# A change to a kernel

A Trainium2 kernel in raw Bass. Each change is traced through the code before it is run; then its result is given, and at the end why.

## The inputs

From the reference program:

~~~python
kernel_name = 'mk_conv_seq_d4_conv_nchw64_578b1a'
~~~

The reference program's inputs, by name, type and shape:

~~~text
x: float32 [4, 64, 64, 64]
L0_conv_dwh_w: float32 [64, 1, 3, 1]
L0_conv_dwh_b: float32 [64]
L0_conv_dww_w: float32 [64, 1, 1, 3]
L0_conv_dww_b: float32 [64]
L0_conv_conv_w: float32 [64, 64, 1, 1]
L0_conv_conv_b: float32 [64]
L0_conv_bn_g: float32 [64]
L0_conv_bn_b: float32 [64]
L0_conv_bn_m: float32 [64]
L0_conv_bn_v: float32 [64]
L0_conv_ln_g: float32 [64]
L0_conv_ln_b: float32 [64]
L0_conv_in_proj_w: float32 [256, 64]
L0_conv_convd_w: float32 [128, 1, 4]
L0_conv_convd_b: float32 [128]
L0_conv_x_proj_w: float32 [36, 128]
L0_conv_dt_proj_w: float32 [128, 4]
L0_conv_dt_proj_b: float32 [128]
L0_conv_A_log: float32 [128, 16]
L0_conv_Dp: float32 [128]
L0_conv_out_proj_w: float32 [64, 128]
L1_conv_hd_w: float32 [96, 64]
L1_conv_hm_in_w: float32 [384, 96]
L1_conv_hm_conv_w: float32 [192, 1, 4]
L1_conv_hm_conv_b: float32 [192]
L1_conv_hm_xproj_w: float32 [198, 192]
L1_conv_hm_dproj_w: float32 [192, 6]
L1_conv_hm_dproj_b: float32 [192]
L1_conv_hm_A_log: float32 [192, 96]
L1_conv_hm_D: float32 [192]
L1_conv_hm_out_w: float32 [96, 192]
L1_conv_hu_w: float32 [64, 96]
L1_conv_hn_gamma: float32 [64]
L1_conv_hn_beta: float32 [64]
L1_conv_hn_mean: float32 [64]
L1_conv_hn_var: float32 [64]
L1_conv_wd_w: float32 [96, 64]
L1_conv_wm_in_w: float32 [384, 96]
L1_conv_wm_conv_w: float32 [192, 1, 4]
L1_conv_wm_conv_b: float32 [192]
L1_conv_wm_xproj_w: float32 [198, 192]
L1_conv_wm_dproj_w: float32 [192, 6]
L1_conv_wm_dproj_b: float32 [192]
L1_conv_wm_A_log: float32 [192, 96]
L1_conv_wm_D: float32 [192]
L1_conv_wm_out_w: float32 [96, 192]
L1_conv_wu_w: float32 [64, 96]
L1_conv_wn_gamma: float32 [64]
L1_conv_wn_beta: float32 [64]
L1_conv_wn_mean: float32 [64]
L1_conv_wn_var: float32 [64]
L2_conv_w1: float32 [32, 64, 3, 3]
L2_conv_b1: float32 [32]
L2_conv_w2: float32 [9, 32, 1, 1]
L2_conv_b2: float32 [9]
L3_conv_in_proj_w: float32 [256, 64]
L3_conv_conv_w: float32 [128, 4]
L3_conv_conv_b: float32 [128]
L3_conv_x_proj_w: float32 [36, 128]
L3_conv_dt_proj_w: float32 [128, 4]
L3_conv_dt_proj_b: float32 [128]
L3_conv_A_log: float32 [128, 16]
L3_conv_D: float32 [128]
L3_conv_out_proj_w: float32 [64, 128]
L3_conv_proj_w: float32 [64, 64]
L3_conv_proj_b: float32 [64]
L3_conv_ln_g: float32 [64]
L3_conv_ln_b: float32 [64]
~~~

## The kernel

This version passes the check below. Parts that the changes do not touch are left out, as marked.

~~~python
from contextlib import ExitStack
import numpy as np
import concourse.bass as bass
from concourse import mybir
F32 = mybir.dt.float32
BF16 = mybir.dt.bfloat16
ALU = mybir.AluOpType
ACT = mybir.ActivationFunctionType
AX_X = mybir.AxisListType.X
B, C, H, W = 4, 64, 64, 64
L = H * W
NT = B * L
TOK = 512
# ... lines 14 to 21 left out
D = 128
NS = 16
RANK = 4
DX = 192
NX = 96
# ... lines 27 to 31 left out
TB = 2 * SEQ
# ... lines 33 to 38 left out
def phase_conv_norm(nc, sem, ident_in, w, x, seq_s, hn_s):
    with ExitStack() as ctx:
        def sb(name, shape):
            return ctx.enter_context(nc.sbuf_tensor("a_" + name, shape, F32))
        def ps(name, shape):
            return ctx.enter_context(nc.psum_tensor("a_" + name, shape, F32))
# ... lines 45 to 51 left out
        center = sb("center", [128, 128])
        mean = sb("mean", [128, 128])
        ident = sb("ident", [128, 128])
        scale = sb("scale", [128, 1])
# ... lines 56 to 64 left out
        pc = ps("pc", [128, TOK])
        pm = ps("pm", [128, TOK])
        pv = ps("pv", [128, TOK])
        pb = ps("pb", [128, 512])
        DWH_B, DWW_B, CONV_B, BN_G, BN_B, BN_M, BN_V, LN_G, LN_B, TH, TW = 0, 1, 2, 3, 4, 5, 6, 7, 8, 9, 12
        s_in, s_img = sem("a_loaded"), sem("a_image_loaded")
        s_pad, s_dve = sem("a_padded"), sem("a_dve_step")
        s_bias, s_lnv = sem("a_bias"), sem("a_bn_rsqrt")
        s_conv, s_seq, s_mean, s_sq = sem("a_conv"), sem("a_seq"), sem("a_centered"), sem("a_squares")
        s_var, s_rstd, s_hn, s_out = sem("a_var"), sem("a_rstd"), sem("a_hn"), sem("a_stored")
        s_ln = sem("a_act_step")
        PREP = 12
        with nc.Block() as block:
# ... lines 78 to 112 left out
            def _(dve):
                k = [0]
                def step(ins):
                    k[0] += 1
                    ins.then_inc(s_dve, 1)
# ... lines 118 to 133 left out
                for g in range(2):
# ... lines 135 to 137 left out
                    for n in range(5):
                        last = v.tensor_scalar(tapw[q, n, q], convT[q, :], taps[q, n:n + 1], None, ALU.mult)
# ... lines 140 to 147 left out
                step(v.tensor_tensor(tmp[:, 0:1], tmp[:, 0:1], scale[:], ALU.mult))
# ... lines 149 to 157 left out
            def _(act):
# ... lines 159 to 163 left out
                a.activation(tmp[:, 1:2], tmp[:, 1:2], ACT.Exp, scale=-0.5).then_inc(s_lnv, 1)
                act.wait_ge(s_dve, PREP)
                with act.Fori(0, HT) as i:
                    act.wait_ge(s_conv, i + 1)
                    act.wait_ge(s_out, i * 96 + 16 * B)
                    a.activation(seq[:], pc[:], ACT.Relu, bias=shift[:], scale=scale[:]).then_inc(s_seq, 1)
# ... lines 170 to 174 left out
                    a.activation(rstd[:], rstd[:], ACT.Exp, scale=-0.5).then_inc(s_rstd, 1)
            @block.tensor
            def _(pe):
                t = nc.tensor
                pe.wait_ge(s_dve, 7)
                t.matmul(pb[:, 0:1], plain[:], sumb[:], start=True, stop=True).then_inc(s_bias, 1)
                pe.wait_ge(s_img, 16 * B)
                with pe.Fori(0, 2) as b2:
                    with pe.Fori(0, TPB) as rb:
# ... lines 184 to 186 left out
                        for n, (dr, dc) in enumerate([(0, 0), (-1, 0), (1, 0), (0, -1), (0, 1)]):
                            mm = t.matmul(pc[:], tapw[:, n, :], xp[:, bass.ds(r + 1 + dr, ROWS), 1 + dc:1 + dc + W],
# ... lines 189 to 191 left out
                        t.matmul(pm[:], center[:], seq[:], start=True, stop=True).then_inc(s_mean, 1)
                        pe.wait_ge(s_sq, i + 1)
                        t.matmul(pv[:], mean[:], sq[:], start=True, stop=True).then_inc(s_var, 1)
def phase_mamba(nc, sem, ident_in, tag, w, u_s, res_s, out_s, reset, final):
    with ExitStack() as ctx:
        def sb(name, shape, dtype=F32):
            return ctx.enter_context(nc.sbuf_tensor(tag + name, shape, dtype))
        def ps(name, shape):
            return ctx.enter_context(nc.psum_tensor(tag + name, shape, F32))
        GV, LAG = 8, 4
        UB = 4
        ident = sb("ident", [128, 128])
        inT = sb("inT", [128, 2 * D])
        cols = sb("cols", [D, 3 + NS])
        CB, DTB, DP, AL = 0, 1, 2, 3
        xpT = sb("xpT", [D, RANK + 2 * NS])
        xpr = sb("xpr", [RANK, D])
        dtT = sb("dtT", [RANK, D])
        outT = sb("outT", [D, C])
        taprow = sb("taprow", [128, 2, D])
        tapw = sb("tapw", [128, 2, D])
        gatew = sb("gatew", [C, D])
        wdt = sb("wdt", [D, D])
        wbc = sb("wbc", [D, 4, 2 * NS])
        sel = sb("sel", [128, 2 * NS, 128], BF16)
        diag_d = sb("diag_d", [D, D])
        amat = sb("amat", [D, NS])
        cbh = sb("cbh", [D, 1])
        keep = sb("keep", [D, TILES])
        eps = sb("eps", [128, 1])
        mark = sb("mark", [1, 8])
        ocols = sb("ocols", [C, 3])
        opw = sb("opw", [C, D])
        pw = sb("pw", [C, C])
        center = sb("center", [C, C])
        mean = sb("mean", [C, 128])
        pjc = sb("pjc", [C, C])
        half = sb("half", [C, 3])
        u = sb("u", [128, 2, SLOT])
        res = sb("res", [C, 2, TOK])
        th = sb("th", [D, TOK])
        tg = sb("tg", [D, TOK])
        v0 = sb("v0", [D, TOK])
        xc = sb("xc", [D, TOK])
        sp = sb("softplus", [D, TOK])
        rest = sb("rest", [128, TOK])
        bc = sb("bc", [128, 2, TOK], BF16)
        gate = sb("gate", [D, 2, TOK])
# ... lines 240 to 246 stand in the diff
        st = sb("st", [D, NS])
        yz = sb("yz", [D, TOK])
        n1 = sb("n1", [C, TOK])
        n2 = sb("n2", [C, TOK])
        n3 = sb("n3", [C, TOK])
# ... lines 252 to 260 stand in the diff
        s_ready, s_done, s_out = sem(tag + "ready"), sem(tag + "tile_done"), sem(tag + "stored")
        s_xz, s_tanh, s_v, s_xc, s_gate = (sem(tag + n) for n in ("in_proj", "tanh", "conv", "xc", "gate"))
        s_rows, s_dtp, s_hi, s_rest, s_mid, s_bc = (sem(tag + n) for n in ("bc_rows", "dt_pre", "bc_high", "bc_rest",
                                                                          "bc_middle", "bc_split"))
        s_act, s_sp, s_dt, s_dx = (sem(tag + n) for n in ("act_step", "softplus", "dt", "dx"))
        s_bb, s_cb, s_a, s_c = (sem(tag + n) for n in ("b_bcast", "c_bcast", "decay", "c_copied"))
        s_b, s_h, s_g, s_y = (sem(tag + n) for n in ("dbx", "states", "c_times_h", "y_added"))
        s_st, s_yz, s_o = (sem(tag + n) for n in ("state_kept", "gated", "out_proj"))
        s_sq, s_var, s_rs, s_pn, s_tn = (sem(tag + n) for n in ("squares", "var", "rstd", "normed", "silu_tanh"))
# ... lines 270 to 276 left out
        with nc.Block() as block:
            @block.sync
            def _(sync):
# ... lines 280 to 285 left out
                if final:
                    loads += [(ocols[:], w["ocols"]), (opw[:], w["opw"]), (pw[:], w["pw"])]
# ... lines 288 to 312 left out
            def _(dve):
                v = nc.vector
                k = [0]
                def step(ins):
                    k[0] += 1
                    ins.then_inc(s_prep, 1)
                    dve.wait_ge(s_prep, k[0])
                v.memset(st[:], 0.0)
                v.memset(keep[:], 1.0)
                v.memset(sel[:], 0.0)
# ... lines 323 to 328 left out
                v.tensor_scalar(gatew[:], inT[0:C, D:2 * D], 0.5, None, ALU.mult)
                step(v.tensor_scalar(taprow[:], taprow[:], 0.5, None, ALU.mult))
                for n in range(2):
                    v.tensor_tensor(tapw[:, n, :], inT[:, 0:D], taprow[:, n, :], ALU.mult)
                v.tensor_scalar(cbh[:], cols[:, CB:CB + 1], 0.5, None, ALU.mult)
                v.tensor_scalar(diag_d[:], ident[:], cols[:, DP:DP + 1], None, ALU.mult)
                for n in range(3):
                    v.tensor_copy(wbc[:, n, :], xpT[:, RANK:RANK + 2 * NS])
                    r = slice(2 * NS * n, 2 * NS * (n + 1))
                    v.tensor_copy(sel[r], ident[r, r].unsqueeze(2).broadcast_to([2 * NS, 2 * NS, 128]))
                dve.wait_ge(s_wps, 1)
                v.tensor_copy(wdt[:], pf[:, 0:D])
                dve.wait_ge(s_aexp, 1)
                step(v.tensor_scalar(amat[:], amat[:], -1.0, None, ALU.mult))
# ... lines 343 to 349 stand in the diff
                    step(v.tensor_copy(outT[:], pb[:, 0, 0:C]))
                for m, (s, n) in enumerate([(s_b, 2), (s_c, 2), (s_h, UB), (s_g, UB), (s_y, GV), (s_out, 16), (s_ready, 1)]):
                    v.memset(mark[:, m:m + 1], 0.0).then_inc(s, n)
# ... lines 353 to 360 left out
                def remainder(T, tp):
                    dve.wait_ge(s_hi, T + 1)
                    v.tensor_tensor(rest[:], pf[:], bc[:, tp], ALU.subtract).then_inc(s_rest, 1)
                def low(T, tp):
                    dve.wait_ge(s_mid, T + 1)
                    v.tensor_tensor(bc[32:64, tp], rest[32:64], bc[32:64, tp], ALU.subtract).then_inc(s_bc, 1)
                def steps(T, tp):
# ... lines 368 to 370 left out
                    v.tensor_tensor(dx[:, tp], dt[:, tp], xc[:], ALU.mult).then_inc(s_dx, 1)
                def gated(T, tp):
                    dve.wait_ge(s_y, (T + 1) * NS + GV)
# ... lines 374 to 381 left out
                def norm(T):
# ... lines 383 to 385 left out
                    v.tensor_scalar(n1[:], n3[:], half[:, 1:2], half[:, 2:3], ALU.mult, ALU.add).then_inc(s_pn, 1)
# ... lines 387 to 390 left out
                    dve.wait_ge(s_out, 16 * T + 16)
                    residual_ready(T, tp)
                    v.tensor_tensor(ot[:], n3[:], res[:, tp], ALU.add).then_inc(s_done, 1)
# ... lines 394 to 406 stand in the diff
                remainder(0, 0)
                low(0, 0)
                steps(0, 0)
                for i, p, before, behind in tiles(dve):
                    dve.wait_ge(s_dx, i + 1)
                    for n in range(NS):
                        product(i, p, n)
# ... lines 414 to 431 left out
                    scan(i, NS - 1)
                    dve.wait_ge(s_h, i * NS + NS + UB)
                    v.tensor_scalar(st[:], hs[:, :, TOK - 1], keep[:, bass.ds(i, 1)], None, ALU.mult).then_inc(s_st, 1)
# ... lines 435 to 444 left out
            def _(act):
                a = nc.scalar
                act.wait_ge(s_w, 16 * NW)
                a.activation(amat[:], cols[:, AL:AL + NS], ACT.Exp).then_inc(s_aexp, 1)
# ... lines 449 to 453 left out
                def high(T, tp):
                    act.wait_ge(s_rows, T + 1)
                    a.activation(bc[:, tp], pf[:], ACT.Copy).then_inc(s_hi, 1)
                def softplus(T, tp):
# ... lines 458 to 461 left out
                    a.activation(sp[:], sp[:], ACT.Exp, scale=-1.0).then_inc(s_act, 1)
                def middle(T, tp):
                    act.wait_ge(s_rest, T + 1)
                    a.activation(bc[0:64, tp], rest[0:64], ACT.Copy).then_inc(s_mid, 1)
# ... lines 466 to 468 left out
                def squares(T, tp):
                    act.wait_ge(s_o, T + 1)
                    a.activation(n1[:], py[0:C, tp], ACT.Identity, bias=half[:, 0:1])
                    a.activation(n2[:], py[0:C, tp], ACT.Square, bias=half[:, 0:1]).then_inc(s_sq, 1)
                def rsqrt(T, tp):
# ... lines 474 to 476 left out
                    a.activation(n2[:], n2[:], ACT.Exp, scale=-0.5).then_inc(s_rs, 1)
# ... lines 478 to 485 left out
                for i, p, before, behind in tiles(act):
                    act.wait_ge(s_dt, i + 1)
                    for n in range(NS):
                        un = i * NS + n
                        act.wait_ge(s_h, un + 1)
# ... lines 491 to 497 stand in the diff
                            tanhs(i + 1)
                        if behind and n == 9:
                            high(i + 1, 1 - p)
# ... lines 501 to 515 left out
            def _(pool):
                g = nc.gpsimd
                for i, p, before, behind in tiles(pool):
                    for n in range(NS):
                        un = i * NS + n
                        pool.wait_ge(s_h, un + 1 + UB)
                        pool.wait_ge(s_c, un + 3)
                        pool.wait_ge(s_y, un + 1)
                        g.tensor_tensor(gv[:, n % GV, :], hs[:, n, :], cv[:, n % UB, :], ALU.mult).then_inc(s_g, 1)
            @block.tensor
            def _(pe):
                t = nc.tensor
                pe.wait_ge(s_w, 16 * NW)
# ... lines 529 to 535 stand in the diff
                pe.wait_ge(s_ready, 1)
                def in_proj(T, tp, first):
                    pe.wait_ge(s_u[tp], T * 16 + (32 if tp == 0 else 16))
                    if not first:
# ... lines 540 to 558 left out
                def add(i, p, n):
                    pe.wait_ge(s_g, i * NS + n + 1 + UB)
                    t.matmul(py[:, p], ident[:], gv[:, n % GV, :], start=False, stop=(n == NS - 1),
# ... lines 562 to 564 left out
                x_proj(0)
                dt_proj(0)
                for i, p, before, behind in tiles(pe):
# ... lines 568 to 577 stand in the diff
                            add(i - 1, 1 - p, NS - LAG + n)
                        if n == LAG - 1:
                            t.matmul(py[:, p], diag_d[:], xc[:], start=True, stop=False, skip_group_check=True)
# ... lines 581 to 592 left out
                for n in range(NS - LAG, NS):
# ... lines 594 to 597 left out
def phase_axis(nc, sem, ident_in, tag, w, x_s, pd_s, acc, vertical):
    with ExitStack() as ctx:
        def sb(name, shape, dtype=F32):
            return ctx.enter_context(nc.sbuf_tensor(tag + name, shape, dtype))
        def ps(name, shape):
            return ctx.enter_context(nc.psum_tensor(tag + name, shape, F32))
        ident = sb("ident", [128, 128])
        tri = sb("tri", [128, TB])
# ... lines 606 to 611 left out
        wbc = sb("wbc", [128, JB, 2, 2 * NX])
# ... lines 613 to 616 left out
        decay = sb("decay", [128, JQ, NX, 16], BF16)
# ... lines 618 to 626 left out
        xc = sb("xc", [128, 2, JB, TB])
        gate = sb("gate", [128, 2, JB * TB])
        ab = sb("ab", [128, JB * TB])
# ... lines 630 to 635 stand in the diff
        pieces = sb("pieces", [128, 3, JB * TB], BF16)
        bct = sb("bct", [128, 2, 2 * 2 * NX])
        lt = sb("lt", [128, 2, 2 * JQ, TB], BF16)
        cbuf = sb("cbuf", [128, 2, 16, DX])
        rbuf = sb("rbuf", [128, 2, 16, DX])
        xr = sb("xr", [128, 3, 2 * DX])
        wr = sb("wr", [128, 3, 4, DX])
        sm = sb("sm", [128, 2, 4, DX])
# ... lines 644 to 646 left out
        pe_e = ps("pe_e", [128, 4, 512])
        pz = ps("pz", [128, 2, 512])
        pdx = ps("pdx", [128, 512])
        pf = ps("pf", [128, 512])
        s_w, s_prep, s_wps, s_aexp, s_ac = (sem(tag + n) for n in ("weights", "prep_step", "weight_product", "a_exp", "a_step"))
        s_go, s_xt, s_pd = sem(tag + "prepared"), sem(tag + "input"), sem(tag + "pieces_stored")
        s_lt = [sem(tag + "pieces_loaded0"), sem(tag + "pieces_loaded1")]
        s_ff, s_fe = sem(tag + "front_full"), sem(tag + "front_free")
        s_th, s_tz, s_act, s_ln, s_dt, s_sf, s_sfx = (sem(tag + n) for n in ("sig_x", "sig_z", "act_step", "log", "dt",
                                                                            "prefix", "suffix"))
        s_p1, s_rest, s_p2, s_pc = (sem(tag + n) for n in ("piece1", "piece_rest", "piece2", "piece3"))
# ... lines 658 to 663 stand in the diff
        TERM_A = (0, 1, 2, 0, 1, 2, 0, 1)
        Y_AT, O_AT, X_AT, DT_AT, BC_AT, Z_AT = 2, 3, 4, 5, 6, 7
        Y_SLOTS = {8: (0, 1), 9: (2, 3), 10: (4,), 11: (5,)}
# ... lines 667 to 672 stand in the diff
            yield 0, 0, 0, True, False
            with eng.Fori(0, NT2 // 2 - 1) as m:
                for k in (1, 2):
                    yield m * 2 + k, k % 2, m + 1, False, False
            yield NT2 - 1, 1, 0, False, True
        raw = cbuf[:].rearrange("p a n d -> p (a n d)")
        raw2 = rbuf[:].rearrange("p a n d -> p (a n d)")
        down2 = raw[0:EX, 0:128]
        inT = raw[0:EX, 128:128 + 2 * DX]
        outw2 = raw[0:EX, 512:512 + 2 * DX].rearrange("e (j g d) -> e j g d", j=JB, g=2)
        upT = raw[0:EX, 1024:1024 + C]
        xpr2 = raw[0:RX, 1280:1280 + 2 * DX].rearrange("r (j g d) -> r j g d", j=JB, g=2)
        dtT = raw[0:RX, 1792:1792 + DX]
        xpT = raw[:, 2048:2048 + JB * 2 * NX].rearrange("p (j n) -> p j n", j=JB)
        taps = raw[:, 3072:3072 + 4 * DX].rearrange("p (k j d) -> p k j d", k=4, j=JB)
        am = raw2[:, 0:JQ * NX]
        arest = raw2[:, JQ * NX:2 * JQ * NX]
        asel = raw2[:, 2 * JQ * NX:3 * JQ * NX]
# ... lines 691 to 696 left out
        with nc.Block() as block:
            @block.sync
            def _(sp):
# ... lines 700 to 706 left out
                for i in range(8):
                    ld(am[16 * i:16 * i + 16].rearrange("p (m n) -> p m n", n=NX),
# ... lines 709 to 718 left out
                def place(tile):
                    return (0, 0) if isinstance(tile, int) else (sp.snap(upper(tile, 3)), sp.snap((tile & 7) * NSEQ))
                def load_x(at, half):
                    b2, row = at
                    for g in range(2):
                        q = slice(64 * g, 64 * g + 64)
                        src = x_s[:, g * HT * TOK:(g + 1) * HT * TOK].rearrange("c (b h w) -> c b h w", b=2, w=W)
                        if vertical:
                            src = src[:, bass.ds(b2, 1), :, bass.ds(row, NSEQ)].squeeze(1)
                            dst = xt3[q, HIST:HIST + SEQ, half * NSEQ:(half + 1) * NSEQ]
                        else:
                            src = src[:, bass.ds(b2, 1), bass.ds(row, NSEQ), :].squeeze(1)
                            dst = xt3[q, half * NSEQ:(half + 1) * NSEQ, HIST:HIST + SEQ]
# ... lines 732 to 734 left out
                with sp.Fori(0, NT2 // 8) as m:
                    for k in range(8):
                        F = m * 8 + k
                        made, stored, used = sp.snap(F + 1), sp.snap(F * 96 + 96), sp.snap(F * GRP + GRP)
                        sp.wait_ge(s_pc, made)
                        for g in range(2):
                            for i in range(3):
                                sp.dma_start(pd_s[i, g * DX:(g + 1) * DX, :].rearrange("(j d) t -> d j t", j=JB),
# ... lines 743 to 753 left out
            def _(dve):
                v = nc.vector
                k = [0]
                def step(ins):
                    k[0] += 1
                    ins.then_inc(s_prep, 1)
# ... lines 760 to 768 left out
                v.tensor_copy(ones[:], ident[0:JB, 0:JB].unsqueeze(2).broadcast_to([JB, JB, TB]))
                step(v.tensor_tensor_scan(tri[:], mask[:, 0:TB], ident[:], 0.0, ALU.mult, ALU.add))
# ... lines 771 to 776 left out
                for g in range(2):
                    q = slice(64 * g, 64 * g + 64)
                    v.tensor_copy(wbc[q, :, g, 0:NX], xpT[q, :, 0:NX])
                    v.tensor_scalar(wbc[q, :, g, NX:2 * NX], xpT[q, :, NX:2 * NX], C_SCALE, None, ALU.mult)
                dve.wait_ge(s_wps, 1)
                for g in range(2):
                    q = slice(64 * g, 64 * g + 64)
                    for tap in range(4):
                        v.tensor_tensor(inw[q, :, tap, q], pe_e[q, 0, 0:DX].rearrange("p (j d) -> p j d", j=JB),
                                        taps[q, tap], ALU.mult)
                    last = v.tensor_copy(inz[q, :, q], pe_e[q, 0, DX:2 * DX].rearrange("p (j d) -> p j d", j=JB))
                step(last)
                dve.wait_ge(s_wps, 1 + JB)
                for kk in range(JB):
                    for g in range(2):
                        q = slice(64 * g, 64 * g + 64)
                        v.tensor_copy(wdt[q, kk, :, q], pe_e[q, 1 + kk, 0:DX].rearrange("p (j d) -> p j d", j=JB))
                dve.wait_ge(s_wps, 4 + JB)
                for j in range(JB):
                    for g in range(2):
                        q = slice(64 * g, 64 * g + 64)
                        v.tensor_copy(wo[q, j, q], pz[q, 0, j * 64:j * 64 + 64])
# ... lines 799 to 813 left out
                for d in range(16):
                    last = v.tensor_scalar(decay[:, :, :, d], asel.rearrange("p (m n) -> p m n", n=NX), low4[:, d:d + 1],
                                           None, ALU.mult)
                step(last)
                for m, (s, n) in enumerate([(s_r, 2), (s_wd, 2), (s_add, UN), (s_res, 1), (s_e, 2 * GRP), (s_go, 1)]):
                    v.memset(mark[:, m:m + 1], 0.0).then_inc(s, n)
                def make_xc(F, q):
                    dve.wait_ge(s_th, F + 1)
                    v.tensor_tensor(xc[:, q].rearrange("p j t -> p (j t)"), pf[:, 0:JB * TB], th[:],
                                    ALU.mult).then_inc(s_fe, 1)
# ... lines 824 to 826 left out
                def make_gate(F, q):
                    dve.wait_ge(s_tz, F + 1)
                    v.tensor_tensor(gate[:, q], pf[:, 0:JB * TB], th[:], ALU.mult).then_inc(s_fe, 1)
                def gated(f, q):
                    dve.wait_ge(s_ff, f + 1)
                    v.tensor_tensor(yz[:].rearrange("p j t -> p (j t)"), pf[:, 0:JB * TB], gate[:, q],
                                    ALU.mult).then_inc(s_fe, 1)
# ... lines 834 to 839 stand in the diff
                    if P % 8 == 0:
                        dve.wait_ge(s_c, T * GRP + 3 * ch + 3)
                    for m in range(2):
                        ins = v.scalar_tensor_tensor(
                            xr[:, P % 3, m * DX:(m + 1) * DX], cbuf[:, ch % 2, (n + m) % 16, :],
                            bct[:, par, g * 2 * NX + n + m:g * 2 * NX + n + m + 1], pdx[:, g * DX:(g + 1) * DX],
                            ALU.mult, ALU.mult)
                    ins.then_inc(s_x, 1)
                def weighted(T, par, P):
                    g, n = P // 48, (P % 48) * 2
                    ch, u = P // 8, (P % 48) // 2
                    if P % 8 == 0:
                        dve.wait_ge(s_r, T * GRP + 3 * ch + 5)
                    if P % 2 == 0:
                        held = {0: 0, 1: UN - 2, 2: UN - 1, 3: UN - 1}.get(u, UN + u - 3)
                        if not (isinstance(T, int) and T == 0 and g == 0 and u == 0):
                            dve.wait_ge(s_add, T * 2 * UN + g * UN + held)
                    dve.wait_ge(s_z, T * PAIRS + P + 1)
                    for m in range(2):
                        at = (P % 2) * 2 + m
                        dst = sm[:, g, at, :] if u == 0 else wr[:, u % 3, at, :]
                        ins = v.scalar_tensor_tensor(
                            dst, pz[:, P % 2, m * DX:(m + 1) * DX],
                            bct[:, par, g * 2 * NX + NX + n + m:g * 2 * NX + NX + n + m + 1],
                            rbuf[:, ch % 2, (n + m) % 16, :], ALU.mult, ALU.mult)
                    ins.then_inc(s_wd, 1)
                make_xc(0, 0)
                prefix(0)
                make_gate(0, 0)
                product(0, 0, 0, 3)
                product(0, 0, 1, 3)
                for T, par, half, first, last in bodies(dve):
                    F, q = T + 1, 1 - par
                    base = T * 6
                    for P in range(PAIRS):
                        if P + 2 < PAIRS:
                            product(T, par, P + 2, None)
                        weighted(T, par, P)
                        if P + 2 >= PAIRS and not last:
                            product(F, q, P + 2 - PAIRS, base + BC_AT + 1)
                        if P == 12 and not first:
                            gated(base + Y_AT, q)
                        if not last:
                            if P == 31:
                                make_xc(F, q)
                            if P == 52:
# ... lines 886 to 890 left out
            def _(act):
# ... lines 892 to 896 left out
                a.activation(bsc[:, 3:4], bsc[:, 3:4], ACT.Exp, scale=-0.5).then_inc(s_aexp, 1)
# ... lines 898 to 906 left out
                def parts(f):
                    act.wait_ge(s_ff, f + 1)
                    a.activation(ab[:], pf[:, 0:JB * TB], ACT.Abs).then_inc(s_act, 1)
                    a.activation(rl[:], pf[:, 0:JB * TB], ACT.Relu).then_inc(s_fe, 1)
# ... lines 911 to 915 left out
                def bc_copy(f, q):
                    act.wait_ge(s_ff, f + 1)
                    a.activation(bct[:, q], pf[:, 0:4 * NX], ACT.Copy).then_inc(s_fe, 1)
                def piece1(F):
                    act.wait_ge(s_sfx, F + 1)
                    if not (isinstance(F, int) and F == 0):
                        act.wait_ge(s_pd, F * 96)
                    a.activation(pieces[:, 0], sfx[:], ACT.Copy).then_inc(s_p1, 1)
                def piece2(F):
                    act.wait_ge(s_rest, F + 1)
                    a.activation(pieces[:, 1], rest[:], ACT.Copy).then_inc(s_p2, 1)
                def out(T, f):
                    act.wait_ge(s_ff, f + 1)
                    if vertical:
                        rows = acc[:, bass.ds(1 + upper(T, 5) * (H + 1), H), bass.ds(1 + (T & 31) * 2, 2)]
                        a.activation(rows.rearrange("p h w -> p w h"), pf[:, 0:TB].rearrange("p (w h) -> p w h", h=H),
                                     ACT.Identity, bias=bsc[:, 1:2], scale=bsc[:, 0:1]).then_inc(s_fe, 1)
                    else:
                        act.wait_ge(s_res, T + 1)
                        a.activation(to[:], pf[:, 0:TB], ACT.Identity, bias=bsc[:, 1:2],
                                     scale=bsc[:, 0:1]).then_inc(s_fe, 1)
# ... lines 937 to 947 stand in the diff
                        act.wait_ge(s_wd, T * PAIRS + 8 * ch - 6)
                    a.activation(rbuf[:, ch % 2, :, 64 * j:64 * j + 64].rearrange("p n (b d) -> p b n d", b=2),
                                 pe_e[:, G % 2 * 2:G % 2 * 2 + 2, :].rearrange("p b (n d) -> p b n d", d=32),
                                 ACT.Sigmoid, bias=consts[:, 1:2], scale=-1.0).then_inc(s_r, 1)
# ... lines 952 to 958 left out
                for j in range(2):
                    c_group(0, 0, j, False)
                for j in range(2):
# ... lines 962 to 967 stand in the diff
                    for ch in range(12):
                        if ch == 11:
                            if last:
                                break
                            TT, nx, free = F, 0, True
                        else:
                            TT, nx, free = T, ch + 1, not (first and ch == 0)
                        for j in range(2):
                            c_group(TT, nx, j, free and j == 0)
                        for j in range(2):
                            r_group(TT, nx, j, free and j == 0)
                        if ch == 2 and not first:
                            out(T - 1, base + O_AT)
                        if not last:
                            if ch == 5:
                                parts(base + DT_AT)
                            if ch == 6:
                                bc_copy(base + BC_AT, q)
                            if ch == 7:
# ... lines 987 to 992 stand in the diff
                            if ch == 5:
                                log(F)
                            if ch == 6:
                                sig_z(base + Z_AT)
                            if ch == 7:
# ... lines 998 to 1000 left out
            def _(pool):
                tt = nc.gpsimd.tensor_tensor
                pool.wait_ge(s_go, 1)
                def steps(F):
                    pool.wait_ge(s_ln, F + 1)
                    tt(dt[:], rl[:], ab[:], ALU.subtract).then_inc(s_dt, 1)
                def make_dx(F, q):
                    pool.wait_ge(s_dt, F + 1)
                    if not (isinstance(F, int) and F == 0):
                        pool.wait_ge(s_dxt, F)
                    tt(dx[:].rearrange("p j t -> p (j t)"), dt[:], xc[:, q].rearrange("p j t -> p (j t)"),
                       ALU.mult).then_inc(s_dx, 1)
                def suffix(F):
                    pool.wait_ge(s_sf, F + 1)
                    s3 = sf[:].rearrange("p (s l) -> p s l", l=SEQ)
                    tt(sfx[:].rearrange("p (s l) -> p s l", l=SEQ), s3,
                       s3[:, :, SEQ - 1:SEQ].broadcast_to([128, 2 * JB, SEQ]), ALU.subtract).then_inc(s_sfx, 1)
                def remainder(F):
                    pool.wait_ge(s_p1, F + 1)
                    tt(rest[:], sfx[:], pieces[:, 0], ALU.subtract).then_inc(s_rest, 1)
                def piece3(F):
                    pool.wait_ge(s_p2, F + 1)
                    tt(pieces[:, 2], rest[:], pieces[:, 1], ALU.subtract).then_inc(s_pc, 1)
                def residual(T, f):
                    slot = (T & 7) * 2
                    pool.wait_ge(s_fe, f + 1)
                    to3 = to[:].rearrange("p (s l) -> p s l", l=SEQ)
                    tt(to3, to3, xt3[:, bass.ds(slot, 2), HIST:HIST + SEQ], ALU.add).then_inc(s_r0, 1)
                    pool.wait_ge(s_r0, T + 1)
                    image = acc[:, bass.ds(1 + upper(T, 5) * (H + 1) + (T & 31) * 2, 2), 1:1 + W]
                    tt(image, image, to3, ALU.add).then_inc(s_res, 1)
                def add(T, g, u):
                    pool.wait_ge(s_wd, T * PAIRS + g * 48 + 2 * u + 4)
# ... lines 1034 to 1039 stand in the diff
                    pool.wait_ge(s_tr, T * 2 + g + 1)
                    if not (isinstance(T, int) and T == 0):
                        pool.wait_ge(s_ff, T * 6 + Y_AT + 1)
                    tt(yb[:, :, g, :], sm[:, g, 0].rearrange("p (j d) -> p j d", j=JB),
                       sm[:, g, 1].rearrange("p (j d) -> p j d", j=JB), ALU.add).then_inc(s_add, 1)
                steps(0)
                make_dx(0, 0)
# ... lines 1047 to 1058 stand in the diff
                            residual(T - 1, T * 6 + O_AT)
                        if not last:
                            if U == 24:
                                steps(F)
                                make_dx(F, q)
                            if U == 26:
                                suffix(F)
                            if U == 29:
# ... lines 1067 to 1072 stand in the diff
            def _(pe):
                t = nc.tensor
                pe.wait_ge(s_w, 16 * NW)
                t.matmul(pe_e[:, 0, 0:2 * DX], down2, inT, start=True, stop=True).then_inc(s_wps, 1)
                for kk in range(JB):
                    t.matmul(pe_e[:, 1 + kk, 0:DX], xpr2[:, kk].rearrange("r g d -> r (g d)"), dtT, start=True,
                             stop=True).then_inc(s_wps, 1)
                for j in range(JB):
                    t.matmul(pz[:, 0, j * 64:j * 64 + 64], outw2[:, j].rearrange("e g d -> e (g d)"), upT, start=True,
                             stop=True).then_inc(s_wps, 1)
                pe.wait_ge(s_go, 1)
                def front_bias(f, row):
                    if not (isinstance(f, int) and f == 0):
                        pe.wait_ge(s_fe, f)
# ... lines 1087 to 1107 left out
                def bc_proj(q, f, k):
                    g, kk = k // JB, k % JB
                    if k == 0:
                        pe.wait_ge(s_fe, f)
                    mm = t.matmul(pf[:, g * 2 * NX:(g + 1) * 2 * NX], xc[:, q, kk, :], wbc[:, kk, g, :],
# ... lines 1113 to 1115 left out
                def gate_proj(F, f, j):
                    if j == 0:
                        pe.wait_ge(s_fe, f)
# ... lines 1119 to 1127 left out
                def turn_dx(F, used):
                    pe.wait_ge(s_dx, F + 1)
                    if used is not None:
                        pe.wait_ge(s_x, used)
                    for j in range(JB):
                        mm = t.matmul(pdx[:, 0:2 * DX].rearrange("p (g e) -> p g e", g=2)[:, :, 64 * j:64 * j + 64],
                                      dx[:, j, :], ident[:].rearrange("p (g e) -> p g e", g=2), start=True, stop=True)
                    mm.then_inc(s_dxt, 1)
                def turn_y(T, q, f, k):
                    j = k // 2
                    if k == 0:
                        pe.wait_ge(s_fe, f)
# ... lines 1140 to 1147 left out
                def out_proj(f, j):
                    if j == 0:
                        pe.wait_ge(s_fe, f)
# ... lines 1151 to 1153 left out
                def fill(T, par, ch, j, b):
                    G = 3 * ch + j
                    if b == 0:
                        pe.wait_ge(s_r, T * GRP + G + 1)
                    g, n0 = ch // 6, ch % 6 * 16
                    for h in range(2):
                        m = j * 4 + 2 * b + h
                        dst = pe_e[:, G % 2 * 2 + b, :].rearrange("p (n d) -> p n d", d=32)[:, :, 16 * h:16 * h + 16]
                        mm = t.matmul(dst, lt[:, par, g * JQ + m, :], decay[:, m, n0:n0 + 16, :], start=True, stop=True)
# ... lines 1163 to 1171 stand in the diff
                front_bias(1, 1)
                for k in range(JB * JB):
                    dt_proj(0, k)
# ... lines 1175 to 1178 left out
                turn_dx(0, None)
                pe.wait_ge(s_lt[0], 128)
                for ch, j in ((0, 0), (0, 1), (0, 2), (1, 0), (1, 1)):
                    for b in range(2):
                        fill(0, 0, ch, j, b)
                sums(0, 0)
                sums(0, 1)
                for T, par, half, first, last in bodies(pe):
                    F, q = T + 1, 1 - par
                    base = T * 6
                    for P in range(PAIRS):
                        ch, at = P // 8, P % 8
                        if P == 84 and not last:
                            pe.wait_ge(s_lt[q], half * 128 + 128)
                        if at in (2, 3) and ch + 1 < 12:
                            fill(T, par, ch + 1, 2, at - 2)
                        elif at in (2, 3) and not last:
                            fill(F, q, 0, 2, at - 2)
                        if at >= 4:
                            j, b = (at - 4) // 2, at % 2
                            if ch + 2 < 12:
                                fill(T, par, ch + 2, j, b)
# ... lines 1201 to 1207 stand in the diff
                            sums(F, P + 2 - PAIRS)
                        if not first:
                            for k in Y_SLOTS.get(P, ()):
                                turn_y(T - 1, q, base + Y_AT, k)
                            if P in (13, 14, 15):
                                out_proj(base + O_AT, P - 13)
                        if not last:
                            if P == 19:
                                front_bias(base + X_AT, 0)
                            for k in X_SLOTS.get(P, ()):
                                in_proj(F, base + X_AT, k)
                            if P == 32:
                                front_bias(base + DT_AT, 1)
                            for k in DT_SLOTS.get(P, ()):
                                dt_proj(q, k)
                            for k in BC_SLOTS.get(P, ()):
                                bc_proj(q, base + BC_AT, k)
                            if P in (51, 52, 53):
                                gate_proj(F, base + Z_AT, P - 51)
# ... lines 1227 to 1230 left out
def phase_filter(nc, sem, ident_in, w, acc, x_s, slots_s):
    with ExitStack() as ctx:
        def sb(name, shape):
            return ctx.enter_context(nc.sbuf_tensor("f_" + name, shape, F32))
        def ps(name, shape):
            return ctx.enter_context(nc.psum_tensor("f_" + name, shape, F32))
# ... lines 1237 to 1244 left out
        sel = sb("sel", [2 * K9, K9, 2, C])
# ... lines 1246 to 1256 left out
        ph = ps("ph", [128, TOK])
        pl = ps("pl", [128, 512])
        pt = ps("pt", [128, TOK])
        pw = ps("pw", [128, 2, TOK])
        s_w, s_prep, s_done, s_out = sem("f_weights"), sem("f_prep_step"), sem("f_tile_done"), sem("f_stored")
        s_h, s_h1, s_h2, s_l, s_d = sem("f_conv1"), sem("f_biased"), sem("f_leaky"), sem("f_logits"), sem("f_dve_step")
        s_lx, s_ex, s_p, s_t, s_wt = sem("f_shifted"), sem("f_exp"), sem("f_softmax"), sem("f_transposed"), sem("f_weights_t")
        s_wb, s_pr, s_sum = sem("f_weight_bcast"), sem("f_product"), sem("f_summed")
        NW = 1 + 2 * 3 + 1
        OUTS = 6
        with nc.Block() as block:
# ... lines 1268 to 1289 left out
            def _(dve):
                v = nc.vector
                k = [0]
                def step(ins):
                    k[0] += 1
                    ins.then_inc(s_prep, 1)
# ... lines 1296 to 1309 left out
                with dve.Fori(0, 2) as b2:
                    with dve.Fori(0, TPB) as rb:
# ... lines 1312 to 1316 left out
                        v.tensor_tensor(lg[:], pl[:, 0:BLK * 2 * K9].rearrange("p (m n) -> p m n", n=K9),
                                        b2r[:].unsqueeze(1).broadcast_to([128, BLK * 2, K9]), ALU.add).then_inc(s_d, 1)
# ... lines 1319 to 1353 left out
            def _(act):
                a = nc.scalar
                act.wait_ge(s_w, 16 * NW)
                with act.Fori(0, HT) as i:
                    act.wait_ge(s_h, i + 1)
                    a.activation(h1[:], ph[0:2 * MID, :], ACT.Identity, bias=b1[:]).then_inc(s_h1, 1)
# ... lines 1360 to 1362 left out
                    a.activation(wt[:], pt[0:2 * K9, :], ACT.Copy).then_inc(s_wt, 1)
            @block.tensor
            def _(pe):
                t = nc.tensor
                def conv(i, r):
# ... lines 1368 to 1373 left out
                    mm.then_inc(s_h, 1)
# ... lines 1375 to 1400 left out
def phase_clear(nc, sem, acc):
    s_clear = sem("acc_cleared")
# ... lines 1403 to 1472 left out
def kernel(**inputs):
# ... lines 1474 to 1476 left out
    arrays, ins = {}, {}
    for name, a in layouts(inputs).items():
        arrays[f"in_{name}"] = a
        ins[name] = nc.dram_tensor(f"in_{name}", a.shape, mybir.dt.from_np(a.dtype), kind="ExternalInput").ap()
# ... lines 1481 to 1485 left out
~~~

## The check

Each version is built for the chip and then run in the instruction-level simulator with its race detector on. The run must end, and the outputs must be finite and agree with the reference within bounds. A version can fail by a data race, a semaphore race, a deadlock, NaN or inf, wrong values, a read of memory that it has not written, or a refusal by the build. The simulator fills memory that was never written with NaN and refuses most reads of bytes that still belong to an earlier tile.

## Change 1, to the kernel above

~~~diff
--- before.py
+++ after.py
@@ -240,7 +240,6 @@
         dt = sb("dt", [D, 2, TOK])
         dx = sb("dx", [D, 2, TOK])
         av = sb("av", [D, UB, TOK])
-        bv = sb("bv", [D, UB, TOK])
         cv = sb("cv", [D, UB, TOK])
         gv = sb("gv", [D, GV, TOK])
         hs = sb("hs", [D, NS, TOK])
@@ -252,9 +251,11 @@
         ot = sb("ot", [C, TOK])
         pf = ps("pf", [128, TOK])
         pg = ps("pg", [128, TOK])
-        pb = ps("pb", [128, 2, TOK])
-        pc = ps("pc", [128, 2, TOK])
+        pb = ps("pb", [128, 3, TOK])
+        pc = ps("pc", [128, TOK])
         py = ps("py", [128, 2, TOK])
+        BANK = (0, 1, 2, 0, 1, 2, 0, 1, 2, 0, 1, 2, 0, 1, 2, 1)
+        FREED = (4, 2, 4) + (3,) * 12 + (2,)
         s_w, s_prep, s_wps, s_aexp = sem(tag + "weights"), sem(tag + "prep_step"), sem(tag + "weights_made"), sem(tag + "a_exp")
         s_u = [sem(tag + "input0"), sem(tag + "input1")]
         s_res = [sem(tag + "residual0"), sem(tag + "residual1")]
@@ -343,7 +344,7 @@
                 if final:
                     v.tensor_tensor(center[:], ident[0:C, 0:C], mean[:, 0:C], ALU.subtract).then_inc(s_wps, 1)
                     dve.wait_ge(s_wps, 3)
-                    v.tensor_copy(half[:, 0:1], pc[0:C, 0, 0:1])
+                    v.tensor_copy(half[:, 0:1], pc[0:C, 0:1])
                     v.tensor_scalar(half[:, 1:3], ocols[:, 1:3], 0.5, None, ALU.mult)
                     v.tensor_copy(pjc[:], pg[0:C, 0:C]).then_inc(s_wps, 1)
                     dve.wait_ge(s_wps, 5)
@@ -394,13 +395,12 @@
                 def product(i, p, n):
                     un = i * NS + n
                     dve.wait_ge(s_bb, un + 1)
-                    dve.wait_ge(s_h, un + 1)
-                    v.tensor_tensor(bv[:, n % UB, :], pb[:, n % 2, :], dx[:, p], ALU.mult).then_inc(s_b, 1)
+                    v.tensor_tensor(pb[:, BANK[n], :], pb[:, BANK[n], :], dx[:, p], ALU.mult).then_inc(s_b, 1)
                 def scan(i, n):
                     un = i * NS + n
                     dve.wait_ge(s_b, un + 3)
                     dve.wait_ge(s_a, un + 1)
-                    v.tensor_tensor_scan(hs[:, n, :], av[:, n % UB, :], bv[:, n % UB, :], st[:, n:n + 1],
+                    v.tensor_tensor_scan(hs[:, n, :], av[:, n % UB, :], pb[:, BANK[n], :], st[:, n:n + 1],
                                          ALU.mult, ALU.add).then_inc(s_h, 1)
                 silu(0)
                 gates(0, 0)
@@ -491,7 +491,7 @@
                         a.activation(av[:, n % UB, :], dt[:, p], ACT.Exp, scale=amat[:, n:n + 1]).then_inc(s_a, 1)
                         act.wait_ge(s_cb, un + 1)
                         act.wait_ge(s_g, un + 1)
-                        a.activation(cv[:, n % UB, :], pc[:, n % 2, :], ACT.Copy).then_inc(s_c, 1)
+                        a.activation(cv[:, n % UB, :], pc[:], ACT.Copy).then_inc(s_c, 1)
                         if before and n == 6 and final:
                             squares(i - 1, 1 - p)
                         if behind and n == 4:
@@ -529,7 +529,7 @@
                 t.matmul(pf[:, 0:D], xpr[:], dtT[:], start=True, stop=True).then_inc(s_wps, 1)
                 if final:
                     pe.wait_ge(s_wps, 2)
-                    t.matmul(pc[0:C, 0, 0:1], center[:], ocols[:, 0:1], start=True, stop=True)
+                    t.matmul(pc[0:C, 0:1], center[:], ocols[:, 0:1], start=True, stop=True)
                     t.matmul(pg[0:C, 0:C], pw[:], center[:], start=True, stop=True).then_inc(s_wps, 1)
                     pe.wait_ge(s_wps, 4)
                     t.matmul(pb[:, 0, 0:C], opw[:], pjc[:], start=True, stop=True).then_inc(s_wps, 1)
@@ -568,10 +568,10 @@
                     pe.wait_ge(s_bc, i + 1)
                     for n in range(NS):
                         un = i * NS + n
-                        pe.wait_ge(s_b, un + 1)
-                        t.matmul(pb[:, n % 2, :], sel[:, n, :], bc[:, p], start=True, stop=True).then_inc(s_bb, 1)
-                        pe.wait_ge(s_c, un + 1)
-                        t.matmul(pc[:, n % 2, :], sel[:, NS + n, :], bc[:, p], start=True, stop=True).then_inc(s_cb, 1)
+                        pe.wait_ge(s_h, un + 1 + UB - FREED[n])
+                        t.matmul(pb[:, BANK[n], :], sel[:, n, :], bc[:, p], start=True, stop=True).then_inc(s_bb, 1)
+                        pe.wait_ge(s_c, un + 2)
+                        t.matmul(pc[:], sel[:, NS + n, :], bc[:, p], start=True, stop=True).then_inc(s_cb, 1)
                         if n >= LAG:
                             add(i, p, n - LAG)
                         elif before:
@@ -630,6 +630,7 @@
         rl = sb("rl", [128, JB * TB])
         dt = sb("dt", [128, JB * TB])
         dx = sb("dx", [128, JB, TB])
+        dxs = sb("dxs", [128, 2, DX])
         sf = sb("sf", [128, JB * TB])
         sfx = sb("sfx", [128, JB * TB])
         rest = sb("rest", [128, JB * TB])
@@ -658,6 +659,7 @@
         s_dx, s_dxt, s_e, s_c, s_r = (sem(tag + n) for n in ("dx", "dx_turned", "exponents", "c_made", "ratio_made"))
         s_x, s_z, s_wd, s_add, s_tr = (sem(tag + n) for n in ("products", "sums", "weighted", "added", "tree"))
         s_r0, s_res = sem(tag + "residual_step"), sem(tag + "residual")
+        s_cb, s_xo, s_dxs = sem(tag + "c_times_b"), sem(tag + "other_products"), sem(tag + "dx_copied")
         PAIRS, GRP, UN = 96, 36, 24
         NT2 = NT // (2 * TB)
         TERM_S = (0, 0, 0, 1, 1, 1, 2, 2)
@@ -667,6 +669,10 @@
         X_SLOTS = {20: (0,), 21: (1,), 22: (2,), 23: (3,), 24: (4, 5), 25: (6, 7), 26: (8,), 27: (9,), 28: (10,), 29: (11,)}
         DT_SLOTS = {33: (0, 1), 34: (2,), 35: (3,), 36: (4,), 37: (5,), 38: (6,), 39: (7,), 40: (8,)}
         BC_SLOTS = {44: (0,), 45: (1,), 46: (2,), 47: (3,), 48: (4, 5)}
+        OTHER = [P for P in range(PAIRS) if P % 8 == 7 or P % 16 == 11]
+        OWN = PAIRS - len(OTHER)
+        def own(P):
+            return sum(1 for k in range(P) if k not in OTHER)
         def upper(i, bits):
             return i >> bits if isinstance(i, int) else (i >> bits).with_bounds(min_val=0, max_val=1)
         def bodies(eng):
@@ -834,6 +840,8 @@
                 def product(T, par, P, bc_done):
                     g, n = P // 48, (P % 48) * 2
                     ch = P // 8
+                    if P in OTHER:
+                        return
                     if P == 0:
                         dve.wait_ge(s_dxt, T + 1)
                         dve.wait_ge(s_fe, bc_done)
@@ -937,11 +945,29 @@
                 def c_group(T, ch, j, free):
                     G = 3 * ch + j
                     if free:
-                        act.wait_ge(s_x, T * PAIRS + 8 * ch - 8)
+                        act.wait_ge(s_z, T * PAIRS + 8 * ch - 8)
                     act.wait_ge(s_e, T * GRP + 2 * GRP + G + 1)
                     a.activation(cbuf[:, ch % 2, :, 64 * j:64 * j + 64].rearrange("p n (b d) -> p b n d", b=2),
                                  pe_e[:, G % 2 * 2:G % 2 * 2 + 2, :].rearrange("p b (n d) -> p b n d", d=32),
                                  ACT.Sigmoid, bias=consts[:, 0:1]).then_inc(s_c, 1)
+                def scale_c(T, q, ch, bc_done):
+                    for P in OTHER:
+                        if P // 8 != ch:
+                            continue
+                        g, n = P // 48, (P % 48) * 2
+                        act.wait_ge(s_c, T * GRP + 3 * ch + 3)
+                        if bc_done is not None:
+                            act.wait_ge(s_fe, bc_done)
+                        for m in range(2):
+                            c = cbuf[:, ch % 2, (n + m) % 16, :]
+                            ins = a.activation(c, c, ACT.Identity,
+                                               scale=bct[:, q, g * 2 * NX + n + m:g * 2 * NX + n + m + 1])
+                        ins.then_inc(s_cb, 1)
+                def dx_copy(F):
+                    act.wait_ge(s_dxt, F + 1)
+                    if not (isinstance(F, int) and F == 0):
+                        act.wait_ge(s_xo, F * len(OTHER))
+                    a.activation(dxs[:].rearrange("p g d -> p (g d)"), pdx[:, 0:2 * DX], ACT.Copy).then_inc(s_dxs, 1)
                 def r_group(T, ch, j, free):
                     G = 3 * ch + j
                     if free:
@@ -962,6 +988,8 @@
                     r_group(0, 0, j, False)
                 c_group(0, 0, 2, False)
                 r_group(0, 0, 2, False)
+                scale_c(0, 0, 0, 3)
+                dx_copy(0)
                 for T, par, half, first, last in bodies(act):
                     F, q = T + 1, 1 - par
                     base = T * 6
@@ -987,6 +1015,11 @@
                                 piece1(F)
                         c_group(TT, nx, 2, False)
                         r_group(TT, nx, 2, False)
+                        if ch == 11:
+                            scale_c(F, q, 0, base + BC_AT + 1)
+                            dx_copy(F)
+                        else:
+                            scale_c(T, par, nx, None)
                         if not last:
                             if ch == 3:
                                 sig_x(base + X_AT)
@@ -1034,6 +1067,13 @@
                     if u > 1:
                         pool.wait_ge(s_add, T * 2 * UN + g * UN + UN + u - 1)
                     tt(sm[:, g], sm[:, g], wr[:, u % 3], ALU.add).then_inc(s_add, 1)
+                def product(T, P):
+                    g, n, ch = P // 48, (P % 48) * 2, P // 8
+                    if P == OTHER[0]:
+                        pool.wait_ge(s_dxs, T + 1)
+                    pool.wait_ge(s_cb, T * len(OTHER) + OTHER.index(P) + 1)
+                    c2 = cbuf[:, ch % 2, n % 16:n % 16 + 2, :]
+                    tt(c2, c2, dxs[:, g:g + 1, :].broadcast_to([128, 2, DX]), ALU.mult).then_inc(s_xo, 1)
                 def tree(T, g):
                     pool.wait_ge(s_add, T * 2 * UN + g * UN + 2 * UN - 1)
                     tt(sm[:, g, 0:2], sm[:, g, 0:2], sm[:, g, 2:4], ALU.add).then_inc(s_tr, 1)
@@ -1047,12 +1087,16 @@
                 suffix(0)
                 remainder(0)
                 piece3(0)
+                product(0, OTHER[0])
                 for T, par, half, first, last in bodies(pool):
                     F, q = T + 1, 1 - par
                     for U in range(48):
                         g, u = U // UN, U % UN
                         if u > 0:
                             add(T, g, u)
+                        for P in OTHER[1:]:
+                            if (P - 7) // 2 == U:
+                                product(T, P)
                         if u == UN - 1:
                             tree(T, g)
                         if U == 10 and not first and not vertical:
@@ -1067,6 +1111,8 @@
                                 remainder(F)
                             if U == 31:
                                 piece3(F)
+                        if U == 47 and not last:
+                            product(F, OTHER[0])
                 if not vertical:
                     residual(NT2 - 1, (NT2 - 1) * 6 + X_AT + 1)
             @block.tensor
@@ -1163,9 +1209,14 @@
                     if b == 1:
                         mm.then_inc(s_e, 1)
                 def sums(T, P):
-                    pe.wait_ge(s_x, T * PAIRS + P + 1)
+                    if P in OTHER:
+                        pe.wait_ge(s_xo, T * len(OTHER) + OTHER.index(P) + 1)
+                        x = cbuf[:, P // 8 % 2, P % 8 * 2:P % 8 * 2 + 2, :].rearrange("p n d -> p (n d)")
+                    else:
+                        pe.wait_ge(s_x, T * OWN + own(P) + 1)
+                        x = xr[:, P % 3, :]
                     pe.wait_ge(s_wd, T * PAIRS + P + 1)
-                    t.matmul(pz[:, P % 2, 0:2 * DX], tri[:], xr[:, P % 3, :], start=True, stop=True).then_inc(s_z, 1)
+                    t.matmul(pz[:, P % 2, 0:2 * DX], tri[:], x, start=True, stop=True).then_inc(s_z, 1)
                 front_bias(0, 0)
                 for k in range(4 * JB):
                     in_proj(0, 0, k)
@@ -1201,7 +1252,7 @@
                             elif not last:
                                 fill(F, q, ch - 10, j, b)
                         if P == 93 and not last:
-                            turn_dx(F, T * PAIRS + PAIRS)
+                            turn_dx(F, T * OWN + OWN)
                         if P + 2 < PAIRS:
                             sums(T, P + 2)
                         elif not last:
~~~

### Trace

1. Hunks in order.
 - Mamba buffers: `bv` goes; `pb` becomes three banks and `pc` one; `BANK` and `FREED` appear.
 - Mamba prep: `pc[0:C, 0:1]` loses an index on DVE and PE.
 - Mamba DVE: `product` works in place in `pb` without its `s_h` wait; `scan` reads `pb`.
 - Mamba ACT: reads `pc[:]`. Mamba PE: waits `s_h` by `FREED`, and `s_c` at `un + 2`.
 - Axis: `dxs`, `s_cb`, `s_xo`, `s_dxs`, `OTHER`, `OWN`, `own`. DVE skips `OTHER`.
 - Axis ACT: `c_group` waits `s_z`; `scale_c` and `dx_copy` are added. Pool gains `product`.
 - Axis PE: `sums` picks `cbuf` or `xr`; `turn_dx` waits `T * OWN + OWN`.

2. PSUM space in mamba: pf 1, pg 1, pb 3, pc 1, py 2, so 8 banks of 2 KiB. That is exactly the size the Trainium skill's PSUM page gives. SBUF there shrinks by 8 KiB per partition.

3. Are the bank distances right? Banks for n=12..15 are 0,1,2,1; the next tile starts 0,1,2. The last user of bank 0 before n=0 is n=12 (distance 4); of bank 1 before n=1 is n=15 (2); of bank 2 before n=2 is n=14 (4); n=3..14 have distance 3; n=15 follows n=13 (2). `FREED` is 4,2,4, twelve 3s, 2. Scan `un` leaves `s_h` at UB+un+1, so `un + 1 + UB - FREED[n]` means scan `un-FREED` completed. On the first tile the waits are 1,4,3,5; the initial 4 meets the first three, and n=3 needs scan 0. Correct.

4. Operand rules: `product` has one PSUM input, one SBUF input and an fp32 PSUM output; `scan` takes `av` from SBUF and `pb` from PSUM. At most one PSUM input each, so both are legal. `scan` waits `s_b >= un + 3` with initial 2, which is product `un` itself, so the same-engine read is ordered.

5. Does removing `s_h` from `product` lose anything? It protected `bv`. PE now waits for the scan before overwriting a bank and DVE waits `s_bb` for its matmul. Other PE writes go to other banks, so no collision there. `s_c >= un + 2` with initial 2 means copy `un-1` done, so single `pc` is free.

6. Mamba deadlock: PE n=15 needs scan 13, and PE n=1 needs the previous tile's scan 15, which DVE issues after its loop with bank 0 already served. No cycle in the printed lines. PE now runs only one `pc` ahead of ACT, so it matters where in_proj and x_proj sit relative to `tanhs` at n=4 and `high` at n=9; lines 581 to 592 are left out and settle nothing here.

7. Axis: `OTHER` is 7,11,15,23,27,31,39,43,47,55,59,63,71,75,79,87,91,95: 18 entries, OWN=78. No entry has P%8==0, so `product`'s guarded waits at P=0 and chunk starts survive the early return. The last own P is 94, so `s_x >= T*78+78` covers every DVE read of `pdx`.

8. `cbuf` reads by PE: P=11 gives ch 1, rows 6:8; Pool uses n=22, n%16=6, the same rows; `scale_c` writes rows 6 and 7. `scale_c` waits `s_c` at 3ch+3, so all three column groups are written. `c2` is [128,2,192] and `dxs` broadcasts to it, all SBUF, legal for Pool. DVE's own products read other rows.

9. Is a chunk slot overwritten early? `c_group` for ch waits `s_z >= T*96+8ch-8`, so sum 8ch-9 is done, the last pair of chunk ch-2. For F, chunk 0: T*96+88, so sum 87, chunk 10, slot 0. PE sums complete in order and each waited its product. Closed.

10. `xr[P % 3]`: `product(P+2)` comes after `weighted(P-1)`, which waited `s_z` for P-1, the former user of that slot. Skipped pairs only leave a slot idle.

11. `dxs` and `pdx`: `dx_copy(F)` waits `s_xo >= F*18`, so Pool has finished with the old `dxs`. Could `turn_dx(F)` overwrite `pdx` before `dx_copy(T)` read it? PE at step 93 has passed sum 91, which waited `s_xo` from a Pool product after `s_dxs >= T+1`. Ordered.

12. Cycles around Pool: product P runs at U=(P-7)//2, after an add that needs pair P-6 at most; sum P is issued at PE step P-2. P=55 runs at U=24 before `steps(F)`; its `s_cb` comes at the end of ACT's ch 5, before `log`. ACT's `parts` at ch 5 needs PE step 40, whose sums up to 42 use chunk 5, already scaled. P=59 precedes `suffix` at U=26, P=63 precedes `remainder` at U=29, and P=71 at U=32 follows `piece3`; the pieces need weighted pair 59 at most on Pool's side. At the tile end PE step 93 gives `s_dxt`, ACT copies, Pool does `product(F, 7)` at U=47, and PE needs it at P=5. No cycle found.

13. `bct`: `scale_c(F, q, 0, base + BC_AT + 1)` waits as DVE's product does, and ACT itself wrote `bct`. For F=0 the count 3 matches `product(0, 0, 0, 3)`.

14. Do ACT and DVE touch the `pdx` bank together? `dx_copy(F)` and DVE's `product(F, 0)` both wait `s_dxt >= F+1`, and nothing orders the two reads. The PSUM page says that two engines reading one bank and quadrant at once collide on silicon. Both are reads, so no byte depends on their order in a data-race sense; whether the simulator's check counts read against read, the Trainium skill does not say. This remains open.

15. Space: `dxs` adds 1536 bytes per partition; the total cannot be formed. Each axis phase adds three semaphores; the allocation in `sem` is not printed.

16. Weighing: counts, slots and orders agree wherever the lines are printed. The open risks would be the unordered ACT and DVE reads of `pdx`, and the hidden mamba slots. The riskiest new write, the in-place `cbuf` chain, is closed by `act.wait_ge(s_z, T * PAIRS + 8 * ch - 8)`. The forecast is a pass, with a bank conflict as the main alternative.

Verdict before the run: it passes the check (chance of passing: 66 in 100).

### Result

The version failed with a data race.

~~~text
PsumBankConflict: PSUM bank conflict (core 0): Activation READ(h_pdx) and the earlier DVE READ(h_pdx) both use PSUM bank 6, partitions 0-31, and nothing orders them: the earlier instruction is DVE instruction #1528 and engine Activation is only synchronized with DVE instructions through #1521.
Prior Instruction I-2893 : DVE TensorScalarPtr out=[dt.float32@h_xr_set+960:[[1152, 128], [1, 192]]] in=[dt.float32@h_cbuf_set+960:[[6144, 128], [1, 192]], dt.float32@h_bct_set+5:[[768, 128], [1, 1]], dt.float32@h_pdx_set:[[512, 128], [1, 192]]] op0=AluOpType.mult reverse0=False op1=AluOpType.mult reverse1=False apply_transpose=False is_tensor_scalar_addr=False is_scalar_tensor_tensor=True is_tensor_tensor_scan=False negate_second_output=False  update:S[h_products]++1
Current Instruction I-5730 : ACT Activation wait:S[h_dx_turned]>=1 out=[dt.float32@h_dxs_set:[[384, 128], [1, 384]]] in=[dt.float32@h_pdx_set:[[512, 128], [1, 384]], 0, 1, 0] func=ActivationFunctionType.Copy  update:S[h_dx_copied]++1
~~~

## Trying a fix

Step 14 found it: DVE #1528 is the `v.scalar_tensor_tensor` in `product(0, 0, 0, 3)`, I-5730 is `dx_copy(0)`; both read `h_pdx`, bank 6. Since `dx_copy` already signals `s_dxs`, having DVE wait for that count orders every tile.

~~~diff
--- before.py
+++ after.py
@@ -844,5 +844,5 @@
                         return
                     if P == 0:
-                        dve.wait_ge(s_dxt, T + 1)
+                        dve.wait_ge(s_dxs, T + 1)
                         dve.wait_ge(s_fe, bc_done)
                     if P % 8 == 0:
~~~

`s_dxs` at T + 1 follows ACT's wait on `s_dxt`, so DVE reads after both the transpose and the copy; `turn_dx(F)` waits for all DVE products before the next copy. The new wait could close a cycle: `dx_copy(F)` needs Pool's P=95 at U=44, fed by weighted pairs up to 89, all before DVE's `product(F, 0)` at step 94. No cycle appears. The left-out mamba slots remain the main risk. Chance of passing: 77 in 100.

The patched version passed the check.

The run confirms the cure: no conflict on `pdx` remains, though the patched version was not run on a chip. DVE now gives up the chance to begin its products before ACT's copy has ended; the three-way split of the work stays. One reading was wrong: the reported read is not in `product(0, 0, 0, 3)`. Offset `h_bct_set+5` is pair 2, from `product(T, par, P + 2, None)` at P=0, still behind the patched wait.

## Why change 1 failed

The deciding rule is in the Trainium skill's PSUM page and in the message: two engines may not use one bank and quadrant at once, reads against reads included. Before the change the printed reads of `pdx` were DVE's alone, in one queue. A run on a chip would meet the fault whenever the reads overlap: the page measured ScalarE reads against VectorE reads raising `PSUM_COLLISION` and mostly returning wrong data.

The trace in hindsight. Step 14 had the fault but played it down: "Both are reads, so no byte depends on their order in a data-race sense". On a chip that is false, since colliding reads mostly return wrong data, and the step had just said from the PSUM page that such reads collide on silicon. The step left open whether the check counts read against read; the result counts the conflict as a data race.

Step 16 then weighed this open point as a mere alternative to a pass, though step 14 had found nothing to order the reads. Its clause "counts, slots and orders agree wherever the lines are printed" is false for these two reads, whose lines are printed.

Step 12 has a wrong number: pair 59 is right for `remainder` at U=29, but `piece3` at U=31 follows an `add` that needs weighted pair 63. No run reports a fault there. A recount of these other numbers holds: the first `FREED` waits 1, 4, 3, 5; 18 entries in `OTHER` and 78 own pairs; `cbuf` rows 6 and 7 for P=11; and 1536 bytes for `dxs`. The "hidden mamba slots" of step 16 were not the fault: the patched version passes with the mamba lines as change 1 left them.

To carry over. When a change lets a second engine read or write a PSUM bank in a quadrant that another engine uses, look for a wait, or a chain of waits, that orders the two accesses against each other; a shared wait on the TensorE producer does not, and two reads that overlap in time collide as well.
